# A change to a kernel

A Trainium2 kernel in raw Bass. Each change is traced through the code before it is run; then its result is given, and at the end why.

## The inputs

The reference program's inputs, by name, type and shape:

~~~text
x: float32 [8, 128, 512]
ctx_4096: float32 [8, 128, 512]
g_xattn: float32 [1]
g_ffn: float32 [1]
L0_xattn_Wq: float32 [1536, 512]
L0_xattn_Wk: float32 [384, 512]
L0_xattn_Wv: float32 [384, 512]
L0_xattn_Wo: float32 [512, 1536]
L0_ffn_gate_qweight: int32 [64, 1376]
L0_ffn_gate_scales: float32 [4, 1376]
L0_ffn_gate_qzeros: int32 [4, 172]
L0_ffn_gate_g_idx: int32 [512]
L0_ffn_up_qweight: int32 [64, 1376]
L0_ffn_up_scales: float32 [4, 1376]
L0_ffn_up_qzeros: int32 [4, 172]
L0_ffn_up_g_idx: int32 [512]
L0_ffn_down_qweight: int32 [172, 512]
L0_ffn_down_scales: float32 [10, 512]
L0_ffn_down_qzeros: int32 [10, 64]
L0_ffn_down_g_idx: int32 [1376]
~~~

## The kernel

This version passes the check below. Parts that the changes do not touch are left out, as marked.

~~~python
from contextlib import ExitStack
import concourse.bass as bass
from concourse import mybir
F32 = mybir.dt.float32
F32R = mybir.dt.float32r
I32 = mybir.dt.int32
ALU = mybir.AluOpType
ACT = mybir.ActivationFunctionType
AX = mybir.AxisListType
P = 128
BATCH, TOK, D = 8, 128, 512
HEADS, KV, HD = 16, 4, 96
GROUP = HEADS // KV
DC = D // P
PAIRS = BATCH // 2
QT = 3
TAIL = 32
INTER = 1376
NT = (INTER + P - 1) // P
LAST_N = INTER - (NT - 1) * P
SCALE = float(HD) ** -0.5
EPS = 1e-5
HIGH, LOW = 0, 1
PASSES = ((HIGH, HIGH), (HIGH, LOW), (LOW, HIGH))
PACK = 8
ZB = 2
NB = INTER // ZB
GATE_GROUPS, DOWN_GROUPS = D // P, INTER // P
UNITS = 2 * KV
PRO_STEPS = """
    k0 k1 k2 H2 H3 H0 H1 K0 q0 K1 q1 K2 q2 Q0.0 v0 Q0.1 v1 Q0.2 v2 q3 q4 q5 Z
    Q1.0 q6 q7 q8 q9 q10 q11 o6 o7 o8 o9 o10 o11 Q1.1 Q1.2 o0 o1 o2 o3 o4 o5 S8 E8 S9 R8 E9""".split()
PAIR_STEPS = """
    V0 V1 R1 V2 V3
    P0 Q2.0 S2 D0 O0 E2 R2 Q2.1
    P1 Q2.2 S3 D1 O1 E3 Y0 R3 L
    P2 Q3.0 Q3.1 S4 D2 O2 E4 Y1 R4 A
    P3 Q3.2 H0 S5 D3 O3 E5 Y2 R5
    P4 H1 H2 S6 H3 D4 O4 E6 Y3 R6
    P5 Q0.0 Q0.1 S7 D5 O5 E7 Y4 R7 Q0.2
    P6 K0 K1 D6 K2 O6 P7 Y5 O7 S8 E8 Y6 Q1.0 Q1.1 R8 Y7 Q1.2 S9 E9""".split()
LAST_STEPS = """
    V0 V1 R1 N0 V2 N1 V3
    P0 Q2.0 S2 D0 O0 E2 R2 Q2.1
    P1 Q2.2 S3 D1 O1 E3 Y0 R3 T0
    P2 Q3.0 Q3.1 S4 D2 O2 E4 Y1 R4 T1
    P3 Q3.2 S5 D3 O3 E5 Y2 R5 N2
    P4 S6 D4 O4 E6 Y3 R6 T2
    P5 S7 D5 O5 E7 Y4 R7
    P6 X0 X1 W0 Y5 X2 O6 X3 P7 G O7 Y6 W1 X4 X5 U Y7""".split()
EARLY = 6
W_EARLY = 2
def pair_steps(last):
    return LAST_STEPS if last else PAIR_STEPS
def ring_jobs(steps):
    return [s for s in steps if s[0] in "VQHKOYXkvqo"]
PRO_JOBS = len(ring_jobs(PRO_STEPS))
PRO_SPLIT = PRO_JOBS
PAIR_JOBS = len(ring_jobs(pair_steps(False)))
PAIR_SPLIT = PAIR_JOBS - UNITS
ATT_BANK = len(ring_jobs(LAST_STEPS)) % 2
ATT_SPLIT = PRO_SPLIT + (PAIRS - 1) * PAIR_SPLIT + len(ring_jobs(LAST_STEPS)) - UNITS
ATT_JOBS = PRO_JOBS + (PAIRS - 1) * PAIR_JOBS + len(ring_jobs(pair_steps(True)))
class Ring:
    def __init__(self, i, steps):
        self.jobs = ring_jobs(steps)
        self.split = [j for j in self.jobs if j[0] != "Y"]
        self.steps = steps
        if isinstance(i, int) and i < 0:
            self.first, self.first_split, self.depth = 0, 0, 4
            self.before = 0
        else:
            self.first, self.first_split = i * PAIR_JOBS + PRO_JOBS, i * PAIR_SPLIT + PRO_SPLIT
            self.depth = 2
            self.before = self.first
    def bank(self, job):
        return self.jobs.index(job) % self.depth
    def done(self, job):
        return self.first + (self.jobs.index(job) + 1)
    def slot(self, job):
        n = self.jobs.index(job)
        if isinstance(self.first, int) and self.depth == 4:
            return max(n - 3, 0)
        return self.first + (n - 1) if n else self.before
    def high(self, job):
        return self.first_split + (self.split.index(job) + 1)
def dequant_blocks(i, last):
    out = [("gate", 0, i, P), ("gate", 1, i, P), ("up", 0, i, P), ("up", 1, i, P)]
    for k in range(3):
        if last and 3 * i + k >= NT:
            continue
        rows = LAST_N if last and 3 * i + k == NT - 1 else P
        out.append(("down", 0, i * 3 + k, rows))
    return out
BLOCKS_PER_PAIR = 7
ZROWS = GATE_GROUPS * ZB
ZTAB = 2 * ZROWS + DOWN_GROUPS
def build(nc, x, ctx, g_xattn, g_ffn, Wq, Wk, Wv, Wo, gate, up, down, out):
    quant = {"gate": gate, "up": up, "down": down}
    with ExitStack() as top:
        def sem(name):
            return top.enter_context(nc.semaphore(name))
        def sbuf(stack, name, shape, dt=F32):
            return stack.enter_context(nc.sbuf_tensor(name, shape, dt))
        x1_scratch = nc.dram_tensor("x1_scratch", (BATCH, TOK, D), F32, kind="Internal").ap()
        wgu_scratch = nc.dram_tensor("wgu_scratch", (2, DC, P, INTER), F32, kind="Internal").ap()
        wo_scratch = nc.dram_tensor("wo_scratch", (KV, P, 2, QT, D), F32, kind="Internal").ap()
        wd_scratch = nc.dram_tensor("wd_scratch", (NT * P, D), F32, kind="Internal").ap()
        table_gu = nc.dram_tensor("table_gu", (2, GATE_GROUPS * ZB, 2, NB), F32, kind="Internal").ap()
        table_d = nc.dram_tensor("table_d", (DOWN_GROUPS, 2, D), F32, kind="Internal").ap()
        ps_scores = top.enter_context(nc.psum_tensor("ps_scores", [P, 2, GROUP * 256], F32))
        ps_pt = top.enter_context(nc.psum_tensor("ps_pt", [P, 2, 512], F32))
        ps_ring = top.enter_context(nc.psum_tensor("ps_ring", [P, 2, 512], F32))
        ident = sbuf(top, "ident", [P, P])
# ... lines 115 to 163 left out
        x2T = sbuf(ffn, "x2T", [P, 2, DC, BATCH * TOK], F32R)
# ... lines 165 to 183 left out
        ring_full, ring_high, ring_free = sem("ring_full"), sem("ring_high"), sem("ring_free")
        s_full, maxed, expd, recip, normed = (sem(n) for n in ("s_full", "maxed", "expd", "recip", "normed"))
        pt_full, pt_high, pt_low = sem("pt_full"), sem("pt_high"), sem("pt_low")
        xres_in, x1_out = sem("xres_in"), sem("x1_out")
        gi_chain = sem("gi_chain")
        zraw_clear, zraw_in, table_out, z_chain = (sem(n) for n in ("zraw_clear", "zraw_in", "table_out", "z_chain"))
        gathered, q_in = [sem("gathered0"), sem("gathered1")], [sem("q_in0"), sem("q_in1")]
        idx_ready, unpacked, w_ready, w_out, dq_chain = (
            sem(n) for n in ("idx_ready", "unpacked", "w_ready", "w_out", "dq_chain"))
        stage_in = [sem("stage_in0"), sem("stage_in1")]
        stage_d_in = [sem("stage_d_in0"), sem("stage_d_in1")]
        gu_high, gu_low, d_high, d_low = (sem(n) for n in ("gu_high", "gu_low", "d_high", "d_low"))
        passed_v, passed_p = sem("passed_v"), sem("passed_p")
        x1_in = [sem(f"x1_in{k}") for k in range(EARLY // 2)]
        f_stat, f_mv, f_var, f_rstd, f_ln = (sem(n) for n in ("f_stat", "f_mv", "f_var", "f_rstd", "f_ln"))
        g_full, u_full, silu_done, h_done, h_high, h_low, down_done = (
            sem(n) for n in ("g_full", "u_full", "silu_done", "h_done", "h_high", "h_low", "down_done"))
        f_y_full, f_y_free = sem("f_y_full"), sem("f_y_free")
        res_in, o_out = sem("res_in"), sem("o_out")
        block = top.enter_context(nc.Block())
        def ring_bank(n):
            return ps_ring[:, n] if n < 2 else ps_pt[:, n - 2]
        def in_rows(src, i):
            return src[bass.ds(i * 2, 2)].rearrange("b p d -> p b d")
        @block.sync
        def _(sp):
            sp.dma_start(wk_raw[0:HD], Wk[0:QT * HD].rearrange("(j p) d -> p j d", p=HD)).then_inc(wk_in, 16)
            sp.dma_start(wk_raw[HD:P], Wk[QT * HD:].rearrange("(j p) d -> p j d", p=TAIL)).then_inc(wk_in, 16)
            sp.dma_start(xin[:, 0:2, :], in_rows(x, 0)).then_inc(x_in, 16)
            sp.dma_start(xin[:, 2:4, :], in_rows(ctx, 0)).then_inc(ctx_in, 16)
# ... lines 214 to 222 left out
            def store_wo(kv, done):
                sp.wait_ge(ring_free, pro.done(f"o{kv * QT + QT - 1}"))
                sp.dma_start(wo_scratch[kv], woT[kv % 2][:].bitcast(F32)).then_inc(done, 16)
            sp.wait_ge(zraw_clear, 1)
# ... lines 227 to 241 left out
            def raw_block(i, last, k):
                name, cb, t, rows = dequant_blocks(i, last)[k]
                qw = quant[name][0]
                width, cols = (NB, INTER) if name != "down" else (D, D)
                if k >= 2:
                    sp.wait_ge(w_out, i * (BLOCKS_PER_PAIR * 16) + (k - 1) * 16)
                src = bass.AP(qw.tensor, t * (P // PACK * cols) + cb * NB, [[cols, rows // PACK], [0, PACK], [1, width]])
                sp.dma_start(dq_q[0:rows, k % 2, 0:width], src).then_inc(q_in[k % 2], 16)
            def store_block(i, last, k):
                name, cb, t, rows = dequant_blocks(i, last)[k]
                sp.wait_ge(w_ready, i * BLOCKS_PER_PAIR + (k + 1))
                if name == "down":
                    dst = wd_scratch[bass.ds(t * P, rows)]
                    sp.dma_start(dst, dq_q[0:rows, k % 2, 0:D].bitcast(F32)).then_inc(w_out, 16)
                else:
                    dst = wgu_scratch[("gate", "up").index(name)].rearrange("c p n -> (c p) n")
                    sp.dma_start(dst[bass.ds(t * P, P), cb * NB:(cb + 1) * NB], dq_q[:, k % 2].bitcast(F32)).then_inc(w_out, 16)
            def load_gu(n):
                w = P if n < NT - 1 else LAST_N
                if n >= 2:
                    sp.wait_ge(gu_low, n - 1)
                for m in range(2):
                    src = wgu_scratch[m, :, :, n * P:n * P + w].rearrange("c p n -> p c n")
                    sp.dma_start(st_gu[:, n % 2, m, :, 0:w], src).then_inc(stage_in[n % 2], 16)
            def load_d(n):
                w = P if n < NT - 1 else LAST_N
                if n >= 2:
                    sp.wait_ge(d_low, n - 1)
                sp.dma_start(st_d[0:w, n % 2], wd_scratch[n * P:n * P + w]).then_inc(stage_d_in[n % 2], 16)
            def body(i, last):
                ring = Ring(i, pair_steps(last))
                blocks = len(dequant_blocks(i, last))
                if last:
                    sp.wait_ge(ring_full, ring.first)
                    for k in range(EARLY // 2):
                        sp.dma_start(x1n[:, 2 * k:2 * k + 2], x1_scratch[2 * k:2 * k + 2].rearrange("m p d -> p m d")).then_inc(x1_in[k], 16)
                if not last:
                    sp.wait_ge(ring_full, ring.first)
                    sp.dma_start(xin[:, 0:2, :], in_rows(x, i + 1)).then_inc(x_in, 16)
                    sp.dma_start(xin[:, 2:4, :], in_rows(ctx, i + 1)).then_inc(ctx_in, 16)
                raw_block(i, last, 0)
                raw_block(i, last, 1)
                for k in range(blocks):
                    store_block(i, last, k)
                    if k + 2 < blocks:
                        raw_block(i, last, k + 2)
                    if last and k == 3:
                        load_gu(0)
                        load_gu(1)
                if last:
                    load_gu(2)
                for b in range(2):
                    sp.wait_ge(ring_free, ring.done(f"Y{UNITS - 2 + b}"))
                    sp.dma_start(x1_scratch[bass.ds(i * 2 + b, 1)].rearrange("b p d -> (b p) d"), xres[:, b]).then_inc(x1_out, 16)
                if not last:
                    sp.wait_ge(w_out, i * (BLOCKS_PER_PAIR * 16) + BLOCKS_PER_PAIR * 16)
                    sp.wait_ge(x1_out, i * 32 + 32)
                    sp.dma_start(xres[:], in_rows(x, i + 1)).then_inc(xres_in, 16)
# ... lines 300 to 307 left out
            def load_res(hf):
                sp.dma_start(res[:], x1_scratch[hf * 4:hf * 4 + 4].rearrange("m p d -> p m d")).then_inc(res_in, 16)
# ... lines 310 to 323 left out
        def _(pool):
# ... lines 325 to 331 left out
            def ln_power(n):
                pool.wait_ge(ln_var, n)
                nc.gpsimd.tensor_tensor(out=rstd[:, 0:2], in0=veps[:, 0:2], in1=neg_half[:, 0:2], op=ALU.pow).then_inc(ln_rstd, 1)
            def ffn_power(k):
                pool.wait_ge(f_var, k + 1)
                cols = slice(2 * k, 2 * k + 2)
                nc.gpsimd.tensor_tensor(out=rstd[:, cols], in0=veps[:, cols], in1=neg_half[:, cols], op=ALU.pow).then_inc(f_rstd, 1)
            def carry():
                pool.sem_inc(passed_p, 1)
            def normalise(i, u):
                pool.wait_ge(recip, i * UNITS + (u + 1))
                carry()
                for h in range(GROUP):
                    op = nc.gpsimd.tensor_scalar(probs[:, u % 2, h], probs[:, u % 2, h], rsums[:, u % 2, h:h + 1], 1.0,
                                                 ALU.mult, ALU.mult)
                op.then_inc(normed, 1)
            def gather(i, last, k):
                name, cb, t, rows = dequant_blocks(i, last)[k]
                width = NB if name != "down" else D
                table = table_d if name == "down" else table_gu.rearrange("m g t n -> (m g) t n")
                pool.wait_ge(idx_ready, i * BLOCKS_PER_PAIR + (k + 1))
                if k >= 2:
                    pool.wait_ge(w_ready, i * BLOCKS_PER_PAIR + (k - 1))
                carry()
                at = bass.IndirectOffsetOnAxis(ap=idx[0:rows, k % 2:k % 2 + 1], axis=0)
                nc.gpsimd.indirect_dma_start(dq_t[0:rows, k % 2, 0:2 * width], None, table.rearrange("g t n -> g (t n)"), at).then_inc(gathered[k % 2], 16)
            def rescale(i, last, k):
                name, cb, t, rows = dequant_blocks(i, last)[k]
                width = NB if name != "down" else D
                pool.wait_ge(unpacked, i * BLOCKS_PER_PAIR + (k + 1))
                w = dq_q[0:rows, k % 2, 0:width].bitcast(F32)
                nc.gpsimd.tensor_tensor(out=w, in0=w, in1=dq_t[0:rows, k % 2, 0:width], op=ALU.mult).then_inc(w_ready, 1)
            pool.wait_ge(const_ready, 3)
            ln_power(1)
            pool.wait_ge(table_out, 16 * 6)
            def follow(i, last, steps):
                blocks = len(dequant_blocks(i, last))
                for step in steps:
# ... lines 370 to 380 left out
            def body(i, last):
                gather(i, last, 0)
                follow(i, last, pair_steps(last))
                if not last:
                    pool.wait_ge(w_ready, i * BLOCKS_PER_PAIR + BLOCKS_PER_PAIR)
# ... lines 386 to 391 left out
        def _(act):
            act.dma_start(gates[:, 0:1], bass.AP(g_xattn.tensor, 0, [[0, P], [1, 1]])).then_inc(small_in, 16)
            act.dma_start(gates[:, 1:2], bass.AP(g_ffn.tensor, 0, [[0, P], [1, 1]])).then_inc(small_in, 16)
            act.wait_ge(gi_chain, 1)
            act.dma_start(gidx_i[:, 0:DC], gate[3].rearrange("(c p) -> p c", p=P), allow_slow_non_contiguous=True).then_inc(small_in, 16)
            act.dma_start(gidx_i[:, DC:2 * DC], up[3].rearrange("(c p) -> p c", p=P), allow_slow_non_contiguous=True).then_inc(small_in, 16)
            act.dma_start(gidx_i[:, 2 * DC:2 * DC + NT - 1],
                           down[3][0:(NT - 1) * P].rearrange("(c p) -> p c", p=P), allow_slow_non_contiguous=True).then_inc(small_in, 16)
            act.dma_start(gidx_i[0:LAST_N, 2 * DC + NT - 1:], down[3][(NT - 1) * P:].rearrange("(c p) -> p c", c=1), allow_slow_non_contiguous=True).then_inc(small_in, 16)
            def high(job_done, bank, dst, cols=512, shape=None, scale=1.0):
                act.wait_ge(ring_full, job_done)
                src = ring_bank(bank)[:, 0:cols]
                if shape:
                    src = src.rearrange(*shape[0], **shape[1])
                if isinstance(dst, list):
                    nc.scalar.activation(dst[1], src[HD:P], ACT.Copy, scale=scale)
                    dst, src = dst[0], src[0:HD]
                nc.scalar.activation(dst, src, ACT.Copy, scale=scale).then_inc(ring_high, 1)
            by_chunk = (("p (c n) -> p c n",), {"c": DC})
            def x_high(m, done, bank):
                high(done, bank, x2T[:, HIGH, :, m * P:(m + 1) * P], shape=by_chunk)
            def load_wo(kv):
                act.dma_start(woT[kv % 2][:].bitcast(F32), wo_scratch[kv]).then_inc(wo_there[kv % 2], 16)
            def split_gu(n):
                w = P if n < NT - 1 else LAST_N
                act.wait_ge(stage_in[n % 2], 32 * (n // 2 + 1))
                nc.scalar.activation(wgu[:, n, HIGH, :, :, 0:w], st_gu[:, n % 2, :, :, 0:w], ACT.Copy).then_inc(gu_high, 1)
            def follow(i, steps):
                ring = Ring(i, steps)
                def evacuate(job):
# ... lines 422 to 432 left out
                    elif job[0] == "o":
                        kv, j = int(job[1:]) // QT, int(job[1:]) % QT
                        if kv < 2 and j == 0:
                            act.wait_ge(wo_stored[kv], 16)
                        high(done, bank, woT[kv % 2][:, HIGH, j])
                    elif job[0] == "O":
                        act.wait_ge(ring_full, done)
                        o, b = ring_bank(bank)[0:HD].rearrange("p (h q) -> p h q", h=GROUP), int(job[1]) % 2
                        for j in range(QT):
                            nc.scalar.activation(oT[HD:P, b, HIGH, j], o[TAIL * j:TAIL * (j + 1), GROUP - 1], ACT.Copy)
                        nc.scalar.activation(oT[0:HD, b, HIGH], o[:, 0:QT], ACT.Copy).then_inc(ring_high, 1)
                    elif job[0] in "kvq":
                        dst, t = {"k": wkT, "v": wvT, "q": wqT}[job[0]], int(job[1:])
                        high(done, bank, dst[:, HIGH, :, t * P:(t + 1) * P], shape=by_chunk)
                    elif job[0] == "X":
                        x_high(int(job[1]), done, bank)
                    else:
                        high(done, bank, hT[:, HIGH, :, int(job[1]), :], shape=by_chunk)
                def exponentials(u):
                    act.wait_ge(maxed, i * UNITS + (u + 1))
                    for h in range(GROUP):
                        op = nc.scalar.activation(probs[:, u % 2, h], ps_scores[:, u % 2, h * 256:(h + 1) * 256], ACT.Exp,
                                                  bias=negmax[:, u % 2, h:h + 1], accum_out=sums[:, u % 2, h:h + 1])
                    op.then_inc(expd, 1)
                for step in steps:
                    if step in ring.split:
                        evacuate(step)
                    elif step[0] == "E":
                        exponentials(int(step[1]))
                        if step == "E8" and steps is PAIR_STEPS:
                            act.wait_ge(ring_full, ring.done("Y5"))
                            load_wo(0)
                    elif step[0] == "W":
                        split_gu(int(step[1]))
                    elif step == "Z":
                        act.wait_ge(small_in, 96)
                        nc.scalar.activation(tgate[:], gates[:], ACT.Tanh).then_inc(tanh_done, 1)
                    elif step[0] == "P":
                        n = int(step[1])
                        if n == 0:
                            act.wait_ge(ring_full, ring.first)
                            act.wait_ge(wo_there[1], i * 32 + 16)
                            load_wo(1)
                        elif n in (3, 5):
                            act.wait_ge(ring_full, ring.done(f"Y{n - 2}"))
                            load_wo((n + 1) // 2 % KV)
                        for t in range(2):
                            act.wait_ge(pt_full, i * (2 * UNITS) + (2 * int(step[1]) + t + 1))
                            nc.scalar.activation(pT[:, HIGH, t], ps_pt[:, t], ACT.Copy).then_inc(pt_high, 1)
            def body(i, last):
                follow(i, pair_steps(last))
# ... lines 484 to 486 left out
            body(PAIRS - 1, True)
            act.wait_ge(ring_free, ATT_JOBS)
            act.wait_ge(w_ready, BLOCKS_PER_PAIR * PAIRS - 1)
            def split_d(n):
                w = P if n < NT - 1 else LAST_N
                act.wait_ge(stage_d_in[n % 2], 16 * (n // 2 + 1))
                nc.scalar.activation(wd[0:w, n, HIGH], st_d[0:w, n % 2], ACT.Copy).then_inc(d_high, 1)
            for hf in range(2):
                for n in range(NT):
                    w, at = (P if n < NT - 1 else LAST_N), hf * NT + n
                    act.wait_ge(g_full, at + 1)
                    if at >= 2:
                        act.wait_ge(h_low, at - 1)
                    nc.scalar.activation(silu[0:w, at % 2], ps_scores[0:w, at % 2, 0:512], ACT.Silu).then_inc(silu_done, 1)
                    if hf == 0:
                        if n == 1:
                            for m in range(EARLY, BATCH):
                                x_high(m, ATT_JOBS + m - EARLY + 1, (ATT_BANK + m - EARLY) % 2)
                        split_d(n)
                    act.wait_ge(h_done, at + 1)
                    if at == NT + 1:
                        act.wait_ge(f_y_full, 4)
                    elif at >= 2:
                        act.wait_ge(down_done, at - 1 - (at > NT))
                    nc.scalar.activation(hidden[0:w, at % 2, HIGH], silu[0:w, at % 2], ACT.Copy).then_inc(h_high, 1)
                    if hf == 0 and n + W_EARLY < NT:
                        split_gu(n + W_EARLY)
        @block.vector
        def _(dve):
# ... lines 516 to 528 left out
            def layer_norm_apply(i_next):
                dve.wait_ge(ln_rstd, i_next + 1)
                for m in range(2):
                    op = nc.vector.tensor_scalar(xin[:, m], xin[:, m], mv[:, m, 0:1], rstd[:, m:m + 1], ALU.subtract, ALU.mult)
                op.then_inc(ln_done, 1)
            def low(high_done, bank, dst, hi, cols=512, shape=None, scale=None):
                dve.wait_ge(ring_high, high_done)
                src = ring_bank(bank)[:, 0:cols]
                if shape:
                    src = src.rearrange(*shape[0], **shape[1])
                def rest(dst, src, hi):
                    if scale is None:
                        return nc.vector.tensor_tensor(dst, src, hi.bitcast(F32), ALU.subtract)
                    return nc.vector.scalar_tensor_tensor(out=dst, in0=src, scalar=scale, in1=hi.bitcast(F32), op0=ALU.mult,
                                                          op1=ALU.subtract)
                if isinstance(dst, list):
                    rest(dst[1], src[HD:P], hi[1])
                    dst, hi, src = dst[0], hi[0], src[0:HD]
                rest(dst, src, hi).then_inc(ring_free, 1)
            dve.wait_ge(const_ready, 5)
            nc.vector.tensor_scalar(shift_row[:], rowno[:], PACK - 1, 2, ALU.bitwise_and, ALU.logical_shift_left).then_inc(shifts_ready, 1)
# ... lines 550 to 552 left out
            def small_work():
# ... lines 554 to 556 left out
                for cols, groups in ((slice(0, 2 * DC), GATE_GROUPS), (slice(2 * DC, 2 * DC + NT), DOWN_GROUPS)):
                    nc.vector.tensor_scalar(gneg[:, cols], gidx[:, cols], 0.0, float(groups), ALU.is_lt, ALU.mult).then_inc(gi_chain, 1)
                dve.wait_ge(gi_chain, 4)
                nc.vector.tensor_tensor(gidx[:], gidx[:], gneg[:], ALU.add).then_inc(gi_chain, 1)
                dve.wait_ge(gi_chain, 5)
                for cols, groups in ((slice(0, 2 * DC), GATE_GROUPS), (slice(2 * DC, 2 * DC + NT), DOWN_GROUPS)):
                    nc.vector.tensor_scalar(gidx[:, cols], gidx[:, cols], 0.0, float(groups - 1), ALU.max, ALU.min).then_inc(gi_chain, 1)
                dve.wait_ge(gi_chain, 7)
                dve.wait_ge(shifts_ready, 1)
# ... lines 566 to 574 left out
            def indices(i, last, k):
                name, cb, t, rows = dequant_blocks(i, last)[k]
                col = {"gate": 0, "up": DC, "down": 2 * DC}[name] + t
                split = ZB if name != "down" else 1
                cb += ZROWS if name == "up" else 0
                nc.vector.tensor_scalar(idx[:, k % 2:k % 2 + 1], gidx[:, bass.ds(col, 1)], float(split), float(cb), ALU.mult, ALU.add).then_inc(idx_ready, 1)
            def unpack(i, last, k):
                name, cb, t, rows = dequant_blocks(i, last)[k]
# ... lines 583 to 585 left out
                dve.wait_ge(q_in[k % 2], transfers)
                q = dq_q[0:rows, k % 2, 0:width]
                nc.vector.tensor_scalar(q, q, shift_row[0:rows, 0:1], PACK * 2 - 1, ALU.logical_shift_right,
                                        ALU.bitwise_and).then_inc(dq_chain, 1)
                dve.wait_ge(gathered[k % 2], transfers)
                dve.wait_ge(dq_chain, n)
                nc.vector.scalar_tensor_tensor(out=q.bitcast(F32), in0=q, scalar=1.0,
                                               in1=dq_t[0:rows, k % 2, width:2 * width].bitcast(I32), op0=ALU.subtract,
                                               op1=ALU.subtract).then_inc(unpacked, 1)
            def x_low(m, done, bank):
                cols = slice(m * P, (m + 1) * P)
                low(done, bank, x2T[:, LOW, :, cols], x2T[:, HIGH, :, cols], shape=by_chunk)
            def ffn_norm(k, rows):
                for m in range(2):
                    nc.vector.bn_stats(bn[:, 2 * k + m], rows[:, m]).then_inc(f_stat, 1)
                dve.wait_ge(f_stat, 2 * k + 2)
                for m in range(2):
                    nc.vector.bn_aggr(mv[:, 2 * k + m], bn[:, 2 * k + m]).then_inc(f_mv, 1)
                dve.wait_ge(f_mv, 2 * k + 2)
                nc.vector.tensor_scalar(veps[:, 2 * k:2 * k + 2], mv[:, 2 * k:2 * k + 2, 1], EPS, None, ALU.add).then_inc(f_var, 1)
            def ffn_norm_apply(k, rows, dst):
                dve.wait_ge(f_rstd, k + 1)
                for m in range(2):
                    op = nc.vector.tensor_scalar(dst[:, m], rows[:, m], mv[:, 2 * k + m, 0:1], rstd[:, 2 * k + m:2 * k + m + 1],
                                                 ALU.subtract, ALU.mult)
                op.then_inc(f_ln, 1)
            def split_gu(n):
                w = P if n < NT - 1 else LAST_N
                dve.wait_ge(gu_high, n + 1)
                nc.vector.tensor_tensor(wgu[:, n, LOW, :, :, 0:w], st_gu[:, n % 2, :, :, 0:w],
                                        wgu[:, n, HIGH, :, :, 0:w].bitcast(F32), ALU.subtract).then_inc(gu_low, 1)
            def follow(i, last, steps):
                ring = Ring(i, steps)
                blocks = len(dequant_blocks(i, last))
                def evacuate(job):
# ... lines 621 to 623 left out
                        def dst(part):
                            return [kT[0:HD, part, j].rearrange("p (b t s) -> p t b s", b=2, t=2),
                                    k3T[TAIL * j:TAIL * (j + 1), part].rearrange("p (b t s) -> p t b s", b=2, t=2)]
# ... lines 627 to 631 left out
                        def dst(part):
                            return [qT[q][0:HD, part, j], q3T[q][TAIL * j:TAIL * (j + 1), part]]
                        low(done, bank, dst(LOW), dst(HIGH), 2 * TOK, scale=SCALE)
                    elif job[0] == "o":
                        kv, j = int(job[1:]) // QT, int(job[1:]) % QT
                        low(done, bank, woT[kv % 2][:, LOW, j], woT[kv % 2][:, HIGH, j])
                    elif job[0] in "kvq":
                        dst, t = {"k": wkT, "v": wvT, "q": wqT}[job[0]], int(job[1:])
                        cols = slice(t * P, (t + 1) * P)
                        low(done, bank, dst[:, LOW, :, cols], dst[:, HIGH, :, cols], shape=by_chunk)
                    elif job[0] == "X":
                        x_low(int(job[1]), done, bank)
                    else:
                        low(done, bank, hT[:, LOW, :, int(job[1]), :], hT[:, HIGH, :, int(job[1]), :], shape=by_chunk)
                def maxima(u):
                    dve.wait_ge(s_full, i * UNITS + (u + 1))
                    nc.vector.tensor_reduce(negmax[:, u % 2], ps_scores[:, u % 2].rearrange("p (h s) -> p h s", h=GROUP),
                                            AX.X, ALU.max, negate=True).then_inc(maxed, 1)
                def reciprocals(u):
                    dve.wait_ge(expd, i * UNITS + (u + 1))
                    nc.vector.reciprocal(rsums[:, u % 2], sums[:, u % 2]).then_inc(recip, 1)
                def attention_out(u):
                    b = u % 2
                    dve.wait_ge(ring_high, ring.high(f"O{u}"))
                    o = ps_ring[0:HD, ring.bank(f"O{u}")].rearrange("p (h q) -> p h q", h=GROUP)
                    hi, lo = oT[:, b, HIGH].bitcast(F32), oT[:, b, LOW]
                    for j in range(QT):
                        nc.vector.tensor_tensor(lo[HD:P, j], o[TAIL * j:TAIL * (j + 1), GROUP - 1], hi[HD:P, j], ALU.subtract)
                    nc.vector.tensor_tensor(lo[0:HD], o[:, 0:QT], hi[0:HD], ALU.subtract).then_inc(ring_free, 1)
                def add_projection(u):
                    b = u % 2
                    if u < 2:
                        dve.wait_ge(xres_in, i * 16 + 16)
                    else:
                        dve.wait_ge(ring_free, ring.done(f"Y{u - 2}"))
                    dve.wait_ge(ring_full, ring.done(f"Y{u}"))
                    nc.vector.scalar_tensor_tensor(out=xres[:, b], in0=ps_ring[:, ring.bank(f"Y{u}")], scalar=tgate[:, 0:1],
                                                   in1=xres[:, b], op0=ALU.mult, op1=ALU.add).then_inc(ring_free, 1)
                for step in steps:
                    n = int(step[1]) if step[1:] else 0
# ... lines 672 to 677 left out
                    elif step[0] == "P":
                        for t in range(2):
                            dve.wait_ge(pt_high, i * (2 * UNITS) + (2 * n + t + 1))
                            nc.vector.tensor_tensor(pT[:, LOW, t], ps_pt[:, t], pT[:, HIGH, t].bitcast(F32), ALU.subtract).then_inc(pt_low, 1)
                    elif step[0] == "O":
                        attention_out(n)
# ... lines 684 to 693 left out
                    elif step == "A":
                        layer_norm_apply(i + 1)
                    elif step[0] == "N":
                        dve.wait_ge(x1_in[n], 16)
                        ffn_norm(n, x1n[:, 2 * n:2 * n + 2])
                    elif step[0] == "T":
                        ffn_norm_apply(n, x1n[:, 2 * n:2 * n + 2], x1n[:, 2 * n:2 * n + 2])
                    elif step[0] == "W":
                        split_gu(n)
            def body(i, last):
                indices(i, last, 0)
                indices(i, last, 1)
                follow(i, last, pair_steps(last))
            follow(-1, False, PRO_STEPS)
            with dve.Fori(0, PAIRS - 1, 1) as i:
                body(i, False)
            body(PAIRS - 1, True)
            dve.wait_ge(ring_free, ATT_JOBS)
            ffn_norm(BATCH // 2 - 1, xres)
            ffn_norm_apply(BATCH // 2 - 1, xres, x1n)
            def split_d(n):
                w = P if n < NT - 1 else LAST_N
                dve.wait_ge(d_high, n + 1)
                nc.vector.tensor_tensor(wd[0:w, n, LOW], st_d[0:w, n % 2], wd[0:w, n, HIGH].bitcast(F32),
                                        ALU.subtract).then_inc(d_low, 1)
            for hf in range(2):
                for n in range(NT):
                    w, at = (P if n < NT - 1 else LAST_N), hf * NT + n
                    dve.wait_ge(silu_done, at + 1)
                    dve.wait_ge(u_full, at + 1)
                    nc.vector.tensor_tensor(silu[0:w, at % 2], ps_scores[0:w, at % 2, 512:1024], silu[0:w, at % 2], ALU.mult).then_inc(h_done, 1)
                    if hf == 0:
                        if n == 1:
                            for m in range(EARLY, BATCH):
                                x_low(m, ATT_SPLIT + m - EARLY + 1, (ATT_BANK + m - EARLY) % 2)
                        split_d(n)
                    dve.wait_ge(h_high, at + 1)
                    nc.vector.tensor_tensor(hidden[0:w, at % 2, LOW], silu[0:w, at % 2],
                                            hidden[0:w, at % 2, HIGH].bitcast(F32), ALU.subtract).then_inc(h_low, 1)
                    if hf == 0 and n + W_EARLY < NT:
                        split_gu(n + W_EARLY)
                dve.wait_ge(res_in, 16 * (hf + 1))
                for m in range(4):
                    dve.wait_ge(f_y_full, hf * 4 + m + 1)
                    bank = ps_pt[:, m] if m < 2 else ps_ring[:, m - 2]
                    nc.vector.scalar_tensor_tensor(out=res[:, m], in0=bank, scalar=tgate[:, 1:2], in1=res[:, m],
                                                   op0=ALU.mult, op1=ALU.add).then_inc(f_y_free, 1)
        @block.tensor
        def _(pe):
            pe.wait_ge(const_ready, 2)
            def transpose_x(m, bank):
                pe.wait_ge(f_ln, m // 2 + 1)
                for c in range(DC):
                    op = nc.tensor.transpose(bank[:, c * P:(c + 1) * P], x1n[:, m % EARLY, c * P:(c + 1) * P], ident[:])
                return op
            def gate_or_up(hf, n, mat):
                w, at = (P if n < NT - 1 else LAST_N), hf * NT + n
                if hf == 0:
                    pe.wait_ge(gu_low, n + 1)
                if at >= 2:
                    pe.wait_ge(silu_done if mat == 0 else h_done, at - 1)
                for c in range(DC):
                    for k, (a, b) in enumerate(PASSES):
                        op = nc.tensor.matmul(ps_scores[0:w, at % 2, mat * 512:mat * 512 + 512], wgu[:, n, a, mat, c, 0:w],
                                              x2T[:, b, c, hf * 512:(hf + 1) * 512],
                                              start=(c == 0 and k == 0), stop=(c == DC - 1 and k == len(PASSES) - 1))
                op.then_inc(g_full if mat == 0 else u_full, 1)
            def follow(i, steps):
                ring = Ring(i, steps)
                def open_slot(job):
                    slot = ring.slot(job)
                    if not (isinstance(slot, int) and slot == 0):
                        pe.wait_ge(ring_free, slot)
                    return ring_bank(ring.bank(job))
                def product(dst, stationary, moving):
                    for c in range(DC):
                        for n, (a, b) in enumerate(PASSES):
                            op = nc.tensor.matmul(dst, stationary(a, c), moving(b, c), start=(c == 0 and n == 0),
                                                  stop=(c == DC - 1 and n == len(PASSES) - 1))
                    return op
                def project(job):
                    bank = open_slot(job)
                    needs = ["H0", "H1", "H2", "H3"] if job[0] == "K" or job[:2] in ("Q0", "Q1") else []
                    if steps is PRO_STEPS and job[0] == "K":
                        needs.append(f"k{job[1]}")
                    if steps is PRO_STEPS and job[0] == "Q":
                        needs.append(f"q{int(job[1]) * QT + int(job[3])}")
                    if needs:
                        pe.wait_ge(ring_free, ring.done(max(needs, key=ring.jobs.index)))
                    if job[0] == "K":
                        cols = slice(int(job[1]) * P, (int(job[1]) + 1) * P)
                        op = product(bank, lambda a, c: wkT[:, a, c, cols], lambda b, c: hT[:, b, c])
                    elif job[0] == "V":
                        m = int(job[1])
                        op = product(bank[:, 0:KV * HD], lambda a, c: hT[:, a, c, m], lambda b, c: wvT[:, b, c])
                    elif job[0] == "Q":
                        t = int(job[1]) * QT + int(job[3])
                        op = product(bank[:, 0:2 * TOK], lambda a, c: wqT[:, a, c, t * P:(t + 1) * P],
                                     lambda b, c: hT[:, b, c, 0:2])
                    elif job[0] in "kvq":
                        t = int(job[1:])
                        raw, arrived, count = {"k": (wk_raw, wk_in, 32), "v": (wv_raw, wv_in, 16), "q": (wq_raw, wq_in[t // QT % KV], 32)}[job[0]]
                        pe.wait_ge(arrived, count)
                        for c in range(DC):
                            op = nc.tensor.transpose(bank[:, c * P:(c + 1) * P], raw[:, t, c * P:(c + 1) * P], ident[:])
                    elif job[0] == "o":
                        kv, j = int(job[1:]) // QT, int(job[1:]) % QT
                        pe.wait_ge(wo_in, 16)
                        for b in range(DC):
                            at = (kv * GROUP + QT) * HD + j * TAIL - HD
                            nc.tensor.transpose(bank[:, b * P:(b + 1) * P], wo_raw[:, b, at:at + P], ident[:])
                            at = (kv * GROUP + j) * HD
                            op = nc.tensor.transpose(bank[0:HD, b * P:(b + 1) * P], wo_raw[:, b, at:at + HD], ident[:])
                    elif job[0] == "X":
                        op = transpose_x(int(job[1]), bank)
                    else:
                        m = int(job[1])
                        if m < 2:
                            pe.wait_ge(ln_done, i + 2)
                        else:
                            pe.wait_ge(ctx_in, i * 16 + 32)
                        for c in range(DC):
                            op = nc.tensor.transpose(bank[:, c * P:(c + 1) * P], xin[:, m, c * P:(c + 1) * P], ident[:])
                    op.then_inc(ring_full, 1)
                def scores(u):
                    kv, b = u // 2 % KV, u % 2
                    if u == UNITS:
                        pe.wait_ge(ring_free, ring.done("K2"))
                    elif u == 2:
                        pe.wait_ge(ring_free, ring.first)
                    elif b == 0:
                        pe.wait_ge(ring_free, ring.done(f"Q{kv}.2"))
                    q = slice(b * TOK, (b + 1) * TOK)
                    s = slice(b * 256, (b + 1) * 256)
# ... lines 828 to 834 left out
                def transpose_probs(u):
                    pe.wait_ge(normed, i * UNITS + (u + 1))
                    for t in range(2):
                        for h in range(GROUP):
                            op = nc.tensor.transpose(ps_pt[:, t, h * P:(h + 1) * P], probs[:, u % 2, h, t * P:(t + 1) * P], ident[:])
                        op.then_inc(pt_full, 1)
                def attend(u):
                    kv, b = u // 2, u % 2
                    bank = open_slot(f"O{u}")
                    if u == 0:
                        pe.wait_ge(ring_free, ring.done("V3"))
                    for t in range(2):
                        pe.wait_ge(pt_low, i * (2 * UNITS) + (2 * u + t + 1))
                        block_ = b if t == 0 else 2 + b
                        for n, (pa, pb) in enumerate(PASSES):
                            op = nc.tensor.matmul(bank[0:HD], v_sb[:, pa, block_, kv * HD:(kv + 1) * HD], pT[:, pb, t],
                                                  start=(t == 0 and n == 0), stop=(t == 1 and n == len(PASSES) - 1))
                    op.then_inc(ring_full, 1)
                def project_out(u):
                    bank = open_slot(f"Y{u}")
                    pe.wait_ge(ring_free, ring.done(f"O{u}"))
                    if u % 2 == 0:
                        kv = u // 2
                        pe.wait_ge(wo_there[kv % 2], i * 32 + (16, 32, 32, 48)[kv])
                    for j in range(QT):
                        for n, (pa, pb) in enumerate(PASSES):
                            op = nc.tensor.matmul(bank, oT[:, u % 2, pa, j], woT[u // 2 % 2][:, pb, j],
                                                  start=(j == 0 and n == 0), stop=(j == QT - 1 and n == len(PASSES) - 1))
                    op.then_inc(ring_full, 1)
                for step in steps:
                    if step in ring.split and step[0] != "O":
                        project(step)
                    elif step in ("G", "U"):
                        pe.wait_ge(ring_free, ring.done("X3"))
                        gate_or_up(0, 0, int(step == "U"))
                    elif step[0] in "SPOY":
                        {"S": scores, "P": transpose_probs, "O": attend, "Y": project_out}[step[0]](int(step[1]))
            def body(i, last):
                follow(i, pair_steps(last))
            follow(-1, PRO_STEPS)
            with pe.Fori(0, PAIRS - 1, 1) as i:
                body(i, False)
            body(PAIRS - 1, True)
            def down_tile(hf, n):
                w, at = (P if n < NT - 1 else LAST_N), hf * NT + n
                pe.wait_ge(h_low, at + 1)
                if hf == 0:
                    pe.wait_ge(d_low, n + 1)
                if n == 0:
                    if hf == 0:
                        pe.wait_ge(ring_free, ATT_JOBS + BATCH - EARLY)
                    else:
                        pe.wait_ge(f_y_free, 4)
                for m in range(4):
                    bank = ps_pt[:, m] if m < 2 else ps_ring[:, m - 2]
                    for k, (a, b) in enumerate(PASSES):
                        op = nc.tensor.matmul(bank, hidden[0:w, at % 2, a, m * P:(m + 1) * P], wd[0:w, n, b],
                                              start=(n == 0 and k == 0), stop=(n == NT - 1 and k == len(PASSES) - 1))
                    if n == NT - 1:
                        op.then_inc(f_y_full, 1)
                if n < NT - 1:
                    op.then_inc(down_done, 1)
            for hf in range(2):
                tokens = slice(hf * 512, (hf + 1) * 512)
                for n in range(NT):
                    w, at = (P if n < NT - 1 else LAST_N), hf * NT + n
                    if at > 0:
                        gate_or_up(hf, n, 0)
                        gate_or_up(hf, n, 1)
                    if at == 1:
                        for m in range(EARLY, BATCH):
                            transpose_x(m, ps_ring[:, (ATT_BANK + m - EARLY) % 2]).then_inc(ring_full, 1)
                    if at > 0:
                        down_tile((at - 1) // NT, (at - 1) % NT)
            down_tile(1, NT - 1)
_INS = ["x", "ctx_4096", "g_xattn", "g_ffn", "L0_xattn_Wq", "L0_xattn_Wk", "L0_xattn_Wv", "L0_xattn_Wo"] + [
    f"L0_ffn_{m}_{w}" for m in ("gate", "up", "down") for w in ("qweight", "scales", "qzeros", "g_idx")]
def kernel(**inputs):
    import numpy as _np
    import concourse.bacc as _bacc
    from concourse import mybir as _mybir
# ... lines 916 to 918 left out
    for name in _INS:
        a = _np.ascontiguousarray(inputs[name])
        arrays[f"in_{name}_dram"] = a
        args.append(nc.dram_tensor(f"in_{name}_dram", a.shape, _mybir.dt.from_np(a.dtype), kind="ExternalInput").ap())
    out = nc.dram_tensor("out_0_dram", (BATCH, TOK, D), F32, kind="ExternalOutput").ap()
# ... lines 924 to 927 left out
~~~

## The check

Each version is built for the chip and then run in the instruction-level simulator with its race detector on. The run must end, and the outputs must be finite and agree with the reference within bounds. A version can fail by a data race, a semaphore race, a deadlock, NaN or inf, wrong values, a read of memory that it has not written, or a refusal by the build. The simulator fills memory that was never written with NaN and refuses most reads of bytes that still belong to an earlier tile.

## Change 1, to the kernel above

~~~diff
--- before.py
+++ after.py
@@ -29,7 +29,7 @@
 UNITS = 2 * KV
 PRO_STEPS = """
     k0 k1 k2 H2 H3 H0 H1 K0 q0 K1 q1 K2 q2 Q0.0 v0 Q0.1 v1 Q0.2 v2 q3 q4 q5 Z
-    Q1.0 q6 q7 q8 q9 q10 q11 o6 o7 o8 o9 o10 o11 Q1.1 Q1.2 o0 o1 o2 o3 o4 o5 S8 E8 S9 R8 E9""".split()
+    Q1.0 q6 q7 q8 q9 q10 q11 o6 o7 o8 o9 o10 o11 Q1.1 S8 Q1.2 S9 o0 o1 o2 o3 o4 o5 E8 R8 E9""".split()
 PAIR_STEPS = """
     V0 V1 R1 V2 V3
     P0 Q2.0 S2 D0 O0 E2 R2 Q2.1
@@ -46,20 +46,18 @@
     P2 Q3.0 Q3.1 S4 D2 O2 E4 Y1 R4 T1
     P3 Q3.2 S5 D3 O3 E5 Y2 R5 N2
     P4 S6 D4 O4 E6 Y3 R6 T2
-    P5 S7 D5 O5 E7 Y4 R7
-    P6 X0 X1 W0 Y5 X2 O6 X3 P7 G O7 Y6 W1 X4 X5 U Y7""".split()
+    P5 S7 D5 O5 E7 X0 X1 R7 Y4 X2 X3
+    P6 Y5 W0 O6 P7 G Y6 O7 U X4 X5 W1 Y7""".split()
 EARLY = 6
 W_EARLY = 2
 def pair_steps(last):
     return LAST_STEPS if last else PAIR_STEPS
 def ring_jobs(steps):
-    return [s for s in steps if s[0] in "VQHKOYXkvqo"]
+    return [s for s in steps if s[0] in "VQHKOYkvqo"]
 PRO_JOBS = len(ring_jobs(PRO_STEPS))
 PRO_SPLIT = PRO_JOBS
 PAIR_JOBS = len(ring_jobs(pair_steps(False)))
 PAIR_SPLIT = PAIR_JOBS - UNITS
-ATT_BANK = len(ring_jobs(LAST_STEPS)) % 2
-ATT_SPLIT = PRO_SPLIT + (PAIRS - 1) * PAIR_SPLIT + len(ring_jobs(LAST_STEPS)) - UNITS
 ATT_JOBS = PRO_JOBS + (PAIRS - 1) * PAIR_JOBS + len(ring_jobs(pair_steps(True)))
 class Ring:
     def __init__(self, i, steps):
@@ -193,6 +191,7 @@
         stage_in = [sem("stage_in0"), sem("stage_in1")]
         stage_d_in = [sem("stage_d_in0"), sem("stage_d_in1")]
         gu_high, gu_low, d_high, d_low = (sem(n) for n in ("gu_high", "gu_low", "d_high", "d_low"))
+        xt_full, xt_high, xt_low = sem("xt_full"), sem("xt_high"), sem("xt_low")
         passed_v, passed_p = sem("passed_v"), sem("passed_p")
         x1_in = [sem(f"x1_in{k}") for k in range(EARLY // 2)]
         f_stat, f_mv, f_var, f_rstd, f_ln = (sem(n) for n in ("f_stat", "f_mv", "f_var", "f_rstd", "f_ln"))
@@ -201,6 +200,8 @@
         f_y_full, f_y_free = sem("f_y_full"), sem("f_y_free")
         res_in, o_out = sem("res_in"), sem("o_out")
         block = top.enter_context(nc.Block())
+        def x_bank(m):
+            return ps_scores[:, m // 2 % 2 if m >= 4 else 0, m % 2 * 512:m % 2 * 512 + 512]
         def ring_bank(n):
             return ps_ring[:, n] if n < 2 else ps_pt[:, n - 2]
         def in_rows(src, i):
@@ -408,8 +409,10 @@
                     dst, src = dst[0], src[0:HD]
                 nc.scalar.activation(dst, src, ACT.Copy, scale=scale).then_inc(ring_high, 1)
             by_chunk = (("p (c n) -> p c n",), {"c": DC})
-            def x_high(m, done, bank):
-                high(done, bank, x2T[:, HIGH, :, m * P:(m + 1) * P], shape=by_chunk)
+            def x_high(m):
+                act.wait_ge(xt_full, m + 1)
+                nc.scalar.activation(x2T[:, HIGH, :, m * P:(m + 1) * P], x_bank(m).rearrange("p (c n) -> p c n", c=DC),
+                                     ACT.Copy).then_inc(xt_high, 1)
             def load_wo(kv):
                 act.dma_start(woT[kv % 2][:].bitcast(F32), wo_scratch[kv]).then_inc(wo_there[kv % 2], 16)
             def split_gu(n):
@@ -444,8 +447,6 @@
                     elif job[0] in "kvq":
                         dst, t = {"k": wkT, "v": wvT, "q": wqT}[job[0]], int(job[1:])
                         high(done, bank, dst[:, HIGH, :, t * P:(t + 1) * P], shape=by_chunk)
-                    elif job[0] == "X":
-                        x_high(int(job[1]), done, bank)
                     else:
                         high(done, bank, hT[:, HIGH, :, int(job[1]), :], shape=by_chunk)
                 def exponentials(u):
@@ -464,6 +465,8 @@
                             load_wo(0)
                     elif step[0] == "W":
                         split_gu(int(step[1]))
+                    elif step[0] == "X":
+                        x_high(int(step[1]))
                     elif step == "Z":
                         act.wait_ge(small_in, 96)
                         nc.scalar.activation(tgate[:], gates[:], ACT.Tanh).then_inc(tanh_done, 1)
@@ -501,7 +504,7 @@
                     if hf == 0:
                         if n == 1:
                             for m in range(EARLY, BATCH):
-                                x_high(m, ATT_JOBS + m - EARLY + 1, (ATT_BANK + m - EARLY) % 2)
+                                x_high(m)
                         split_d(n)
                     act.wait_ge(h_done, at + 1)
                     if at == NT + 1:
@@ -592,9 +595,11 @@
                 nc.vector.scalar_tensor_tensor(out=q.bitcast(F32), in0=q, scalar=1.0,
                                                in1=dq_t[0:rows, k % 2, width:2 * width].bitcast(I32), op0=ALU.subtract,
                                                op1=ALU.subtract).then_inc(unpacked, 1)
-            def x_low(m, done, bank):
+            def x_low(m):
                 cols = slice(m * P, (m + 1) * P)
-                low(done, bank, x2T[:, LOW, :, cols], x2T[:, HIGH, :, cols], shape=by_chunk)
+                dve.wait_ge(xt_high, m + 1)
+                nc.vector.tensor_tensor(x2T[:, LOW, :, cols], x_bank(m).rearrange("p (c n) -> p c n", c=DC),
+                                        x2T[:, HIGH, :, cols].bitcast(F32), ALU.subtract).then_inc(xt_low, 1)
             def ffn_norm(k, rows):
                 for m in range(2):
                     nc.vector.bn_stats(bn[:, 2 * k + m], rows[:, m]).then_inc(f_stat, 1)
@@ -639,8 +644,6 @@
                         dst, t = {"k": wkT, "v": wvT, "q": wqT}[job[0]], int(job[1:])
                         cols = slice(t * P, (t + 1) * P)
                         low(done, bank, dst[:, LOW, :, cols], dst[:, HIGH, :, cols], shape=by_chunk)
-                    elif job[0] == "X":
-                        x_low(int(job[1]), done, bank)
                     else:
                         low(done, bank, hT[:, LOW, :, int(job[1]), :], hT[:, HIGH, :, int(job[1]), :], shape=by_chunk)
                 def maxima(u):
@@ -700,6 +703,8 @@
                         ffn_norm_apply(n, x1n[:, 2 * n:2 * n + 2], x1n[:, 2 * n:2 * n + 2])
                     elif step[0] == "W":
                         split_gu(n)
+                    elif step[0] == "X":
+                        x_low(n)
             def body(i, last):
                 indices(i, last, 0)
                 indices(i, last, 1)
@@ -725,7 +730,7 @@
                     if hf == 0:
                         if n == 1:
                             for m in range(EARLY, BATCH):
-                                x_low(m, ATT_SPLIT + m - EARLY + 1, (ATT_BANK + m - EARLY) % 2)
+                                x_low(m)
                         split_d(n)
                     dve.wait_ge(h_high, at + 1)
                     nc.vector.tensor_tensor(hidden[0:w, at % 2, LOW], silu[0:w, at % 2],
@@ -741,15 +746,21 @@
         @block.tensor
         def _(pe):
             pe.wait_ge(const_ready, 2)
-            def transpose_x(m, bank):
+            def transpose_x(m):
                 pe.wait_ge(f_ln, m // 2 + 1)
+                if m in (2, 3):
+                    pe.wait_ge(xt_low, m - 1)
+                if m >= EARLY:
+                    pe.wait_ge(h_done, 1)
                 for c in range(DC):
-                    op = nc.tensor.transpose(bank[:, c * P:(c + 1) * P], x1n[:, m % EARLY, c * P:(c + 1) * P], ident[:])
-                return op
+                    op = nc.tensor.transpose(x_bank(m)[:, c * P:(c + 1) * P], x1n[:, m % EARLY, c * P:(c + 1) * P], ident[:])
+                op.then_inc(xt_full, 1)
             def gate_or_up(hf, n, mat):
                 w, at = (P if n < NT - 1 else LAST_N), hf * NT + n
                 if hf == 0:
                     pe.wait_ge(gu_low, n + 1)
+                if at < 3:
+                    pe.wait_ge(xt_low, (4, 6, 8)[at])
                 if at >= 2:
                     pe.wait_ge(silu_done if mat == 0 else h_done, at - 1)
                 for c in range(DC):
@@ -804,8 +815,6 @@
                             nc.tensor.transpose(bank[:, b * P:(b + 1) * P], wo_raw[:, b, at:at + P], ident[:])
                             at = (kv * GROUP + j) * HD
                             op = nc.tensor.transpose(bank[0:HD, b * P:(b + 1) * P], wo_raw[:, b, at:at + HD], ident[:])
-                    elif job[0] == "X":
-                        op = transpose_x(int(job[1]), bank)
                     else:
                         m = int(job[1])
                         if m < 2:
@@ -865,8 +874,9 @@
                     if step in ring.split and step[0] != "O":
                         project(step)
                     elif step in ("G", "U"):
-                        pe.wait_ge(ring_free, ring.done("X3"))
                         gate_or_up(0, 0, int(step == "U"))
+                    elif step[0] == "X":
+                        transpose_x(int(step[1]))
                     elif step[0] in "SPOY":
                         {"S": scores, "P": transpose_probs, "O": attend, "Y": project_out}[step[0]](int(step[1]))
             def body(i, last):
@@ -882,7 +892,7 @@
                     pe.wait_ge(d_low, n + 1)
                 if n == 0:
                     if hf == 0:
-                        pe.wait_ge(ring_free, ATT_JOBS + BATCH - EARLY)
+                        pe.wait_ge(ring_free, ATT_JOBS)
                     else:
                         pe.wait_ge(f_y_free, 4)
                 for m in range(4):
@@ -903,7 +913,7 @@
                         gate_or_up(hf, n, 1)
                     if at == 1:
                         for m in range(EARLY, BATCH):
-                            transpose_x(m, ps_ring[:, (ATT_BANK + m - EARLY) % 2]).then_inc(ring_full, 1)
+                            transpose_x(m)
                     if at > 0:
                         down_tile((at - 1) // NT, (at - 1) % NT)
             down_tile(1, NT - 1)
~~~

### Trace

1. The diff in order.
- `PRO_STEPS`: S8 and S9 move ahead of o0 to o5 (ps_scores, qT, kT, s_full).
- `LAST_STEPS`: X0 to X5, O7 and Y6 are reordered around G and U.
- `ring_jobs`: X leaves the ring, and `ATT_BANK` and `ATT_SPLIT` go.
- New semaphores xt_full, xt_high, xt_low.
- New `x_bank(m)` maps token tiles to ps_scores.
- ACT: `x_high(m)` waits on xt_full and increments xt_high.
- DVE: `x_low(m)` waits on xt_high and increments xt_low.
- X branches move from the evacuators (on PE, from `project`) to step handlers on ACT, DVE and PE.
- PE: `transpose_x` gains waits on xt_low and h_done. `gate_or_up` gains `xt_low, (4, 6, 8)[at]`. The wait on X3 goes.
- `down_tile` waits for ATT_JOBS only. The late transposes leave ps_ring.

2. Prologue: can S8 read qT too early? Job indices are K2 = 11, Q0.2 = 17, o11 = 34, Q1.1 = 35, Q1.2 = 36, o5 = 42. `scores(8)` waits only for K2 (12), which does not cover Q0.2 (18). PE has already passed the `open_slot` of Q1.1, though, with slot 35 - 3 = 32. That covers every Q0 job and every K job. `(8 // 2) % 4` is kv 0, so Q1 data is not its input. The lines 828 to 834 are left out, so the operands of the matmul are not visible.

3. Can the moved S8 block the prologue? DVE at S8 waits for s_full = -8 + 9 = 1. PE issues S8 right after Q1.1, before Q1.2, and DVE drains Q1.1 before it reaches S8. ACT has no S step and still meets E8 after o5. R8 follows E8 through `dve.wait_ge(expd, ...)`. No cycle appears.

4. Ring count without X. The last list holds V 4, Q 6, O 8, Y 8, so 26 jobs. `ATT_JOBS` takes its length from the same function, and each of the jobs increments ring_full and ring_free once. The tail order is O5 Y4 Y5 O6 Y6 O7 Y7, alternating two banks. Y6 opens on Y5 and waits for O6; O7 opens on O6; Y7 opens on Y6 and waits for O7. The counts agree.

5. Banks from `m // 2 % 2 if m >= 4 else 0`, evaluated by hand:
- m = 0, 1, 2, 3: half 0, banks 0, 1, 0, 1.
- m = 4: 4 // 2 = 2, 2 % 2 = 0, so half 0, bank 0.
- m = 5: half 0, bank 1.
- m = 6: 6 // 2 = 3, 3 % 2 = 1, so half 1, columns 0:512.
- m = 7: half 1, columns 512:1024.
The gate and up products use half `at % 2`, gate in 0:512 and up in 512:1024.

6. X0 and X1 against attention unit 6, which also lies in half 0. Could E6 on ACT still be reading? PE has passed O5, which waits for pt_low of P5. That follows pt_high, issued on ACT after E6. ACT is strict FIFO by the Trainium skill's PSUM page, and the pt_high increment hangs on a later ACT instruction. The maximum of unit 6 precedes E6. X0 is therefore ordered behind the readers. X2 reuses the bank of X0 and waits for xt_low 1; X3 waits for 2. Both close.

7. G and U on half 0: `pe.wait_ge(xt_low, (4, 6, 8)[at])` with at = 0 waits for 4, so tiles 0 to 3 are drained and x2T for hf 0 is complete. W0 gives gu_low 1 on both evacuating engines without needing G. This start is sound.

8. X4 and X5 follow U on PE. Is the gate result at = 0 consumed first? `transpose_x(4)` waits only for f_ln 3, because m is neither 2 or 3 nor at least EARLY. It writes half 0, columns 0:512, precisely the destination of G. `transpose_x(5)` writes the destination of U. ACT runs its body, including `x_high(4)` behind xt_full 5 and `x_high(5)` behind 6, before it reaches `ACT.Silu` for at = 0. The silu reads therefore come after the overwrite in every schedule. That gives wrong values for hidden block 0 of the first half. It is no race, since xt_full orders the reads behind the writes.

9. Late tiles. PE at = 1 runs both products into half 1; the wait is xt_low 6. It then calls `transpose_x(6)`, whose waits are f_ln 4 and `pe.wait_ge(h_done, 1)`. The target is half 1, columns 0:512, which holds gate at = 1. What protects the reader? ACT at n = 1 reads `ps_scores[0:w, 1, 0:512]` after g_full 2 and increments silu_done to 2. PE takes no silu_done wait before tile 6: the `at >= 2` wait belongs to a later product. h_done 1 comes from the multiply of at = 0, which reads half 0.

10. Is there another path that orders that read before the write? f_ln 4 comes from `ffn_norm_apply(BATCH // 2 - 1, ...)`, run by DVE before its block loop. xt_low 6 comes from the body. Neither depends on silu of at = 1. In the other direction, silu at = 1 precedes `x_high(6)` on ACT, so xt_full 7 does not order the write before the read either. `down_tile(0, 0)`, with its h_low wait, is issued after the transposes. The PE write of tile 6 and the ACT read of bank (1, 0) are unordered both ways.

11. The same holds for tile 7: it writes half 1, columns 512:1024, while DVE at = 1 reads that range after silu_done 2 and u_full 2. PE has only h_done 1. The Trainium skill's PSUM page says that a TensorE write beside a ScalarE or VectorE access in one bank and quadrant collides, and that the hardware does not arbitrate.

12. Remaining places. At = 2 waits for xt_low 8 and silu_done or h_done 1. ACT and DVE reach tiles 6 and 7 inside n = 1 after their own silu or multiply, so no deadlock is seen. ps_ring and ps_pt are free of X, so `down_tile` needs only ATT_JOBS. The x1n rows 0:2 are rewritten after DVE waits for all ring jobs, and X0 and X1 precede Y7 on PE. Transposes are fp32 into fp32 PSUM, one bank each, hence legal.

13. Weighing: the swapped halves cause two faults. The overwrite of the first gate and up products gives wrong values, visible only at the final comparison. The unordered PE writes of tiles 6 and 7 against the at = 1 readers exist in the dependency graph whatever the timing, and the race detector meets them during the run. The forecast is a data race on ps_scores half 1, with wrong values behind it.

Verdict before the run: it fails with a data race (chance of passing: 3 in 100).

### Result

The version failed with a data race.

~~~text
PsumBankConflict: PSUM bank conflict (core 0): Activation READ(ps_scores) and the earlier PE WRITE(ps_scores) both use PSUM bank 2, partitions 0-31, and nothing orders them: the earlier instruction is PE instruction #2340 and engine Activation is only synchronized with PE instructions through #2324.
Prior Instruction I-4098 :  PE Matmult out=[dt.float32@ps_scores_set+1408:[[2048, 128], [1, 128]]] in=[dt.float32@ident_set:[[128, 128], [1, 128]], dt.float32@x1n_set+384:[[3072, 128], [1, 128]]] start_tensor_calc=True stop_tensor_calc=True is_transpose=True tile_size=(128, 128) tile_position=(0, 0)  update:S[xt_full]++1
Current Instruction I-1218 : ACT Activation wait:S[g_full]>=2 out=[dt.float32@silu_set+512:[[1024, 128], [1, 512]]] in=[dt.float32@ps_scores_set+1024:[[2048, 128], [1, 512]], 0, 1, 0] func=ActivationFunctionType.Silu  update:S[silu_done]++1
~~~

## Trying a fix

Steps 9 and 10 found this. The PE line's xt_full, x1n_set+384 and ps_scores_set+1408 are the last chunk of tile 6; the Activation line's g_full>=2 and ps_scores_set+1024 are the silu at = 1. Step 8's overwrite has the same source, x_bank's swapped halves.

~~~diff
--- before.py
+++ after.py
@@ -202,5 +202,5 @@
         block = top.enter_context(nc.Block())
         def x_bank(m):
-            return ps_scores[:, m // 2 % 2 if m >= 4 else 0, m % 2 * 512:m % 2 * 512 + 512]
+            return ps_scores[:, 1 if m in (4, 5) else 0, m % 2 * 512:m % 2 * 512 + 512]
         def ring_bank(n):
             return ps_ring[:, n] if n < 2 else ps_pt[:, n - 2]
~~~

Tiles 4 and 5 enter half 1 after unit 7's readers, and xt_low 6 drains them before the products at = 1. Tiles 6 and 7 enter half 0 after h_done 1, which follows both readers at = 0; xt_low 8 holds the products at = 2. No new wait or count appears. The remaining risk is a later fault in the change, such as a release of ps_ring or an overlay in left-out lines; a pass is likely. Chance of passing: 92 in 100.

The patched version passed the check.

The pass, in the simulator and not on a chip, confirms that the values agree and that the detector meets no conflict. The reported pair is still unordered, but it no longer shares a bank: tile 6 now writes half 0, while the silu at = 1 reads half 1. The same patched line moves tiles 4 and 5 off the products at = 0. The patch cures the fault with the waits already there. It adds no order and keeps the X tiles in ps_scores. The forecast's remaining risk, an overlay in left-out lines, was a guess; the check met none.

## Why change 1 failed

Two engines that use one PSUM bank and quadrant need an order between them; the message and the Trainium skill's PSUM page both give this rule. The change put tile 6 in half 1 of `ps_scores` behind `h_done` 1, which follows only the readers of half 0 at = 0, so nothing ordered its write against the silu at = 1. Before the change the late tiles went to `ps_ring`, and f_ln 4 came only after DVE had waited for `ring_free` to reach `ATT_JOBS`. On a chip the write could replace gate values before the silu reads them, or collide with that read.

The trace in hindsight. The verdict before the first run was right, and steps 9 and 10 decided it; both hold. Step 11, on tile 7 against the DVE multiply, follows from the same lines but is not named by the message. Step 8's second fault stands in the printed code of the failing version, but its wrong values were never seen, since the race ended that run first. The patched version lacks it, because tiles 4 and 5 go to half 1. Step 2 left the operands of the score matmuls open, and step 3 relied on DVE's handling of S8 in left-out lines; the pass of the patched version settles both for the simulator only.

To carry over. When transposes move into PSUM halves shared with double-buffered products, tabulate for each tile the half it writes and the last product or tile written there before it. Then check that some awaited count, directly or through a chain of waits, is reached only after the readers of that earlier write; a count that follows only the readers of the other half does not do.
